# A change to a kernel

A Trainium2 kernel in raw Bass. Each change is traced through the code before it is run; then its result is given, and at the end why.

## The inputs

From the reference program:

~~~python
kernel_name = 'mk_adaln_d2_jaxref_r8_ca90e5'
~~~

The reference program's inputs, by name, type and shape:

~~~text
L0_attn_hidden_states: float32 [8, 256, 128]
L0_attn_Wq: float32 [128, 128]
L0_attn_bq: float32 [128]
L0_attn_Wv: float32 [128, 128]
L0_attn_bv: float32 [128]
L0_attn_anomaly_matrix: float32 [128, 128]
L0_ffn_router_w: float32 [128, 8]
L0_ffn_router_b: float32 [8]
L0_ffn_sw1: float32 [128, 256]
L0_ffn_sb1: float32 [256]
L0_ffn_sw2: float32 [256, 128]
L0_ffn_sb2: float32 [128]
L0_ffn_rw1: float32 [8, 128, 256]
L0_ffn_rb1: float32 [8, 256]
L0_ffn_rw2: float32 [8, 256, 128]
L0_ffn_rb2: float32 [8, 128]
L0_c: float32 [8, 128]
L0_wmod: float32 [128, 768]
L1_attn_Wq: float32 [128, 128]
L1_attn_bq: float32 [128]
L1_attn_Wk: float32 [128, 128]
L1_attn_bk: float32 [128]
L1_attn_Wv: float32 [128, 128]
L1_attn_bv: float32 [128]
L1_attn_temperature: float32 [16, 1, 1]
L1_ffn_gate_w: float32 [8, 128]
L1_ffn_w_gate: float32 [8, 128, 176]
L1_ffn_w_up: float32 [8, 128, 176]
L1_ffn_w_down: float32 [8, 176, 128]
L1_ffn_sw_gate: float32 [128, 176]
L1_ffn_sw_up: float32 [128, 176]
L1_ffn_sw_down: float32 [176, 128]
L1_ffn_shared_gate_w: float32 [1, 128]
L1_c: float32 [8, 128]
L1_wmod: float32 [128, 768]
~~~

## The kernel

This version passes the check below. Parts that the changes do not touch are left out, as marked.

~~~python
from contextlib import ExitStack
import concourse.bass as bass
from concourse import mybir
D = 128
B, S = 8, 256
TOK = B * S
NT = TOK // D
TPB = S // D
NP = B // 2
TPP = NT // NP
PT = TOK // NP
E = 8
H0 = 256
C0 = H0 // D
H1 = 176
F1 = (E + 1) * H1
C1 = -(-F1 // D)
FP = C1 * D
HEADS, DH = 16, 8
HPG = 4
NG = B * HEADS // HPG
GPB = HEADS // HPG
GPP = NG // NP
GT = HPG * DH * 2
KVR = 4
LAG = 4
GR = 4
STEPS0 = (E + 1) * C0
EPS = 1e-5
def two_block_adaln(nc, a, out, scratch):
    fp32, fp32r = mybir.dt.float32, mybir.dt.float32r
    bf16, u32 = mybir.dt.bfloat16, mybir.dt.uint32
    ACT, ALU, AX = mybir.ActivationFunctionType, mybir.AluOpType, mybir.AxisListType
    with ExitStack() as ctx:
        def sb(name, shape, dt=fp32):
            return ctx.enter_context(nc.sbuf_tensor(name, shape, dt))
        def sem(name):
            return ctx.enter_context(nc.semaphore(name))
        X = sb("X", [128, NT, D])
        SC = sb("SC", [128, NT, D])
        AO = SC
        XT = sb("XT", [128, TOK])
        XH = sb("XH", [128, 2, PT], fp32r)
        XL = sb("XL", [128, 2, PT], fp32r)
        qT = sb("qT", [128, TOK])
        with ExitStack() as early:
            def sb_early(name, shape, dt=fp32):
                return early.enter_context(nc.sbuf_tensor(name, shape, dt))
            PR = sb_early("PR", [128, NT, S])
            PRT = sb_early("PRT", [128, B, TPB, S])
            tqT = sb_early("tqT", [128, TOK])
            V = sb_early("V", [128, NT, D])
# ... lines 53 to 55 left out
        EX = sb("EX", [128, 3, HPG, 2 * S])
        VS = sb("VS", [128, 2, GPP, S], fp32r)
        KS = sb("KS", [128, 2, GPP, S], fp32r)
        HH = tqT
# ... lines 60 to 64 left out
        hidf = tmp[:, 2:4, :]
        hidf0 = tmp
        with ExitStack() as first:
            stage0 = first.enter_context(nc.sbuf_tensor("stage0", [128, 2 * STEPS0 * D], fp32))
        with ExitStack() as between:
            EX3 = between.enter_context(nc.sbuf_tensor("EX3", [128, HPG, 2 * S], fp32))
        hidh = sb("hidh", [128, 3, PT], fp32r)
        hidl = sb("hidl", [128, 3, PT], fp32r)
        O = sb("O", [128, 2, GPB, S])
        def ex1(g, j):
            return EX[:, g % 4, j, :] if g % 4 < 3 else EX3[:, j, :]
        stage1 = tmp[:, :, :].rearrange("p r n -> p (r n)")[:, 0:FP]
# ... lines 77 to 84 left out
        WH = sb("WH", [128, 3 * FP], fp32r)
        WL = sb("WL", [128, 3 * FP], fp32r)
        wmod = sb("wmod", [128, 2, 6 * D])
        act_out = wmod[:, :, :].rearrange("p l n -> p (l n)").rearrange("p (r n) -> p r n", r=3)
        cT = sb("cT", [128, 2, B]); scT = sb("scT", [128, 2, B])
        G = sb("G", [128, GR, PT])
# ... lines 91 to 101 left out
        RP = 2 * TPP
# ... lines 103 to 106 left out
        W = sb("W", [128, RP, E + 1]); res = sb("res", [128, RP, E + 1])
        WT = sb("WT", [128, 2, PT])
# ... lines 109 to 114 left out
        P = ctx.enter_context(nc.psum_tensor("P", [128, 8, PT], fp32))
        names = ["ld_c", "ld_i", "ld_mod0", "ld_mod1", "ld_b", "ld_w0", "ld_v0", "ld_up0", "ld_down0", "ld_w1", "ld_r1", "silu_done",
# ... lines 117 to 120 left out
                 "s0_ps", "nm0_ready", "p0_ready", "pt_ps", "pt_sb", "c0_ps", "c0_read", "x0_ready",
                 "w0_high", "w0_low", "zeroed", "stage_loaded", "w1_high", "w1_low",
                 "xh_ready", "xl_ready", "r_ps", "rd_ready", "rex_ready", "w_ready", "wt_ps", "wt_sb",
                 "up_ps", "act_ready", "bc_read", "high_ready", "low_ready", "down_done",
                 "y_sb", "z_ps", "z_read", "g_ps", "u_ps", "gact_ready", "u_read",
                 "q1_ps", "q1_sb", "kv_ps",
                 "kvs_ready", "s1_ps", "nm1_ready", "e1_ready", "rz_ready", "qs_ready", "c1_ps",
# ... lines 128 to 138 left out
        mrow_in = [sem(f"mrow_in{l}") for l in range(2)]
        gate_in = [sem(f"gate_in{r}") for r in range(GR)]
        block = ctx.enter_context(nc.Block())
        def per_partition(v, n):
            return v.rearrange("(p n) -> p n", n=n)
        def tiles(p):
            return range(TPP * p, TPP * p + TPP)
        def half(p):
            return slice(TPP * (p % 2), TPP * (p % 2) + TPP)
        def summed(n):
            return min(n, NP) * STEPS0 + max(n - NP, 0) * C1
        def cols(p):
            return slice(PT * p, PT * p + PT)
        def block0(i):
            return (i + E * C0) % STEPS0
        def experts_of(n):
            i = n % C1
            rows = range(i * D, i * D + D)
            return sorted({min(r // H1, E) for r in rows})
        def gate_loads(q):
            return 1 if q < NP * E else len(experts_of(q - NP * E))
        def gates_loaded(q):
            return 16 * sum(gate_loads(m) for m in range(q % GR, q + 1, GR))
        def gates_used(q):
            return C0 * (q + 1) if q < NP * E else NP * E * C0 + q - NP * E + 1
        N_LD = {"ld_c": 3, "ld_i": 1, "ld_mod0": 1, "ld_mod1": 1, "ld_b": 7, "ld_w0": 3, "ld_v0": 2, "ld_up0": 2, "ld_down0": 2, "ld_w1": 6, "ld_r1": 2}
        @block.sync
        def _(sp):
            def load(dst, src, name):
                sp.dma_start(dst, src).then_inc(s[name], 16)
            def load_x(p):
                sp.dma_start(X[:, TPP * p:TPP * p + TPP, :],
                             a["x"].rearrange("(t p) d -> p t d", p=128)[:, TPP * p:TPP * p + TPP, :]
                             ).then_inc(ld_x[p], 16)
# ... lines 173 to 208 left out
            load(w1q[:, :], a["L1_attn_Wq"], "ld_w1")
            load(w1vk[:, 0:D], a["L1_attn_Wv"], "ld_w1")
            load(w1vk[:, D:2 * D], a["L1_attn_Wk"], "ld_w1")
            load(b1q[:, :], per_partition(a["L1_attn_bq"], 1), "ld_w1")
            load(b1k, a["L1_attn_bk"].partition_broadcast(128), "ld_w1")
            load(temp[:, :], a["tempT"], "ld_w1")
            load(rw1[:, 0:E], a["gate_wT"], "ld_r1")
            load(rw1[:, E:E + 1], a["shared_gateT"], "ld_r1")
            def load_experts_1(w):
                sp.wait_ge(s["zeroed"], w + 1)
                if w < 2:
                    routed, shared = (("L1_ffn_w_gate", "L1_ffn_sw_gate"), ("L1_ffn_w_up", "L1_ffn_sw_up"))[w]
                    sp.dma_start(stage1[:, 0:E * H1].rearrange("p (e i) -> p e i", e=E),
                                 a[routed].rearrange("e d i -> d e i")).then_inc(s["stage_loaded"], 16)
                    sp.dma_start(stage1[:, E * H1:F1], a[shared]).then_inc(s["stage_loaded"], 16)
                else:
                    n = E * H1 // D
                    down = stage1.rearrange("p (c d) -> p c d", d=D)
                    sp.dma_start(down[:, 0:n, :],
                                 a["L1_ffn_w_down"].rearrange("e i d -> (e i) d").rearrange("(c p) d -> p c d", p=128)
                                 ).then_inc(s["stage_loaded"], 16)
                    sp.dma_start(down[:, n, :], a["L1_ffn_sw_down"][0:D, :]).then_inc(s["stage_loaded"], 16)
                    sp.dma_start(down[0:H1 - D, n + 1, :], a["L1_ffn_sw_down"][D:H1, :]
                                 ).then_inc(s["stage_loaded"], 16)
            def gates_store(n):
                sp.wait_ge(s["wt_sb"], n + 1)
                sp.dma_start(scratch["gw"][n, 0:E + n // NP, :], WT[0:E + n // NP, n % 2, :]).then_inc(gw_out, 16)
            def gate_load(q):
                if q < NP * E:
                    n, first = q // E, q % E == 0
                else:
                    n, first = NP + (q - NP * E) // C1, (q - NP * E) % C1 == 0
                if first:
                    sp.wait_ge(gw_out, 16 * (n + 1))
                if q >= GR:
                    sp.wait_ge(s["bc_read"], gates_used(q - GR))
                if q < NP * E:
                    sp.dma_start(G[:, q % GR, :], scratch["gw"][n, q % E, :].partition_broadcast(D)
                                 ).then_inc(gate_in[q % GR], 16)
                    return
                i = (q - NP * E) % C1
                for e in experts_of(q - NP * E):
                    lo = max(e * H1 - i * D, 0)
                    hi = min((e + 1) * H1 - i * D, D) if e < E else D
                    sp.dma_start(G[lo:hi, q % GR, :], scratch["gw"][n, e, :].partition_broadcast(hi - lo)
                                 ).then_inc(gate_in[q % GR], 16)
            def kv_store(p, part=None):
                for t in tiles(p) if part is None else tiles(p)[2 * part:2 * part + 2]:
                    sp.wait_ge(s["kvs_ready"], t + 1)
                    sp.dma_start(scratch["kv"][:, t * D:(t + 1) * D, :].rearrange("o p c -> p o c"),
                                 kvs[:, t % KVR, :, :].bitcast(fp32)).then_inc(kv_out[t % KVR], 16)
# ... lines 260 to 281 left out
            def store_rows(p):
                sp.wait_ge(s["z_read"], NP + p + 1)
                sp.dma_start(out.rearrange("(t p) d -> p t d", p=128)[:, TPP * p:TPP * p + TPP, :],
                             X[:, TPP * p:TPP * p + TPP, :]).then_inc(stored, 16)
# ... lines 286 to 331 left out
        def _(pool):
            nc.gpsimd.memset(ones[:, :], 1.0).then_inc(s["pool_const"], 1)
            nc.gpsimd.memset(mhalf[:, :], -0.5).then_inc(s["pool_const"], 1)
            nc.gpsimd.memset(phalf[:, :], 0.5).then_inc(s["pool_const"], 1)
            nc.gpsimd.memset(db0[:, :], 0.0).then_inc(s["pool_const"], 1)
            nc.gpsimd.memset(WT[:, :, :], 0.0).then_inc(s["wt_clear"], 1)
            pool.wait_ge(s["pool_const"], 4)
            def root(k, p):
                pool.wait_ge(s[f"ve_ready{k}"], p + 1)
                ts = slice(TPP * p, TPP * p + TPP)
                nc.gpsimd.tensor_tensor(rstd[:, k, ts], ve[:, k, ts], mhalf[:, 0:TPP], ALU.pow
                                        ).then_inc(s[f"rstd_ready{k}"], 1)
            def norm(p):
                pool.wait_ge(s["ss_ready"], p + 1)
                ts = slice(TPP * p, TPP * p + TPP)
                nc.gpsimd.tensor_tensor(nrm[:, ts], ss[:, ts], phalf[:, 0:TPP], ALU.pow
                                        ).then_inc(s["nrm_ready"], 1)
            def add_attention0(b):
                pool.wait_ge(s["c0_read"], b + 1)
                ts = slice(TPB * b, TPB * b + TPB)
                nc.gpsimd.tensor_tensor(X[:, ts, :], X[:, ts, :], ctmp[:, b % 2, :, :], ALU.add
                                        ).then_inc(s["x0_ready"], 1)
            def low_input(l, p):
                n = NP * l + p
                pool.wait_ge(s["xh_ready"], n + 1)
                nc.gpsimd.tensor_tensor(XL[:, p % 2, :], XT[:, cols(p)], XH[:, p % 2, :].bitcast(fp32), ALU.subtract
                                        ).then_inc(s["xl_ready"], 1)
            root(0, 0)
            root(0, 1)
            norm(0)
            root(0, 2)
            norm(1)
            root(0, 3)
            norm(2)
            norm(3)
            add_attention0(0)
            add_attention0(1)
            root(1, 0)
            for b in range(2, 4):
                add_attention0(b)
            root(1, 1)
            low_input(0, 0)
            for b in range(4, B):
                add_attention0(b)
            def low_part(u, source):
                pool.wait_ge(s["high_ready"], u + 1)
                if u >= 3:
                    pool.wait_ge(s["down_done"], u - 2)
                nc.gpsimd.tensor_tensor(hidl[:, u % 3, :], source, hidh[:, u % 3, :].bitcast(fp32), ALU.subtract
                                        ).then_inc(s["low_ready"], 1)
            for u in range(NP * STEPS0):
                p, i = divmod(u, STEPS0)
                low_part(u, act_out[:, u % 3, :] if i < C0 else hidf0[:, u % 4, :])
                if p + 1 < NP and i == 4:
                    low_input(0, p + 1)
                if p >= 1 and i == 8:
                    root(2, p - 1)
                if p + 2 < NP and i == 6:
                    root(1, p + 2)
            def clear(w):
                if w == 0:
                    pool.wait_ge(s["down_done"], summed(NP))
                    pool.wait_ge(s["low_ready"], NP * STEPS0)
                else:
                    pool.wait_ge(s["w1_low"], 4 * w)
                if w < 2:
                    nc.gpsimd.memset(stage1[:, F1:FP], 0.0).then_inc(s["zeroed"], 1)
                else:
                    nc.gpsimd.memset(stage1[:, FP - D:FP], 0.0).then_inc(s["zeroed"], 1)
            def split(w, q):
                pool.wait_ge(s["stage_loaded"], 16 * (2, 4, 7)[w])
                c = slice(q * FP // 4, (q + 1) * FP // 4)
                d = slice(w * FP + q * FP // 4, w * FP + (q + 1) * FP // 4)
                nc.gpsimd.tensor_copy(WH[:, d], stage1[:, c]).then_inc(s["w1_high"], 1)
                pool.wait_ge(s["w1_high"], 4 * w + q + 1)
                nc.gpsimd.tensor_tensor(WL[:, d], stage1[:, c], WH[:, d].bitcast(fp32), ALU.subtract
                                        ).then_inc(s["w1_low"], 1)
            def queries(g):
                pool.wait_ge(s["rz_ready"], g + 1)
                pool.wait_ge(s["q1_sb"], g // GPP + 1)
                if g >= 2:
                    pool.wait_ge(s["c1_ps"], g - 1)
                q = qT[:, GT * g:GT * g + GT].rearrange("p (j d h) -> p j d h", j=HPG, d=DH)
                for h in range(2):
                    last = nc.gpsimd.tensor_tensor(
                        qs4[:, g % 2, :, h, :, :],
                        q[:, :, :, h].unsqueeze(2).broadcast_to([128, HPG, HPG, DH]),
                        rz1[:, g % 4, :, h].unsqueeze(2).unsqueeze(3).broadcast_to([128, HPG, HPG, DH]), ALU.mult)
                last.then_inc(s["qs_ready"], 1)
            def attention_residual(b):
                ts = slice(TPB * b, TPB * b + TPB)
                pool.wait_ge(ao_in[b], 16)
                nc.gpsimd.tensor_tensor(AO[:, ts, :], AO[:, ts, :],
                                        mrow1[:, b, :].unsqueeze(1).broadcast_to([128, TPB, D]), ALU.mult
                                        ).then_inc(s["gated"], 1)
                pool.wait_ge(s["gated"], b + 1)
                nc.gpsimd.tensor_tensor(X[:, ts, :], X[:, ts, :], AO[:, ts, :], ALU.add).then_inc(s["x1_ready"], 1)
            clear(0)
            for g in range(NG):
# ... lines 431 to 435 left out
                if g == 8:
                    clear(1)
                if g == 18:
                    clear(2)
                for w, quarters in enumerate(((4, 5, 6, 7), (11, 13, 15, 17), (23, 25, 26, 27))):
                    if g in quarters:
                        split(w, quarters.index(g))
                for p in range(2):
                    i = g - GPP * p
                    if i in (10, 12):
                        attention_residual(2 * p + i // 2 - 5)
                if g in (20, 26):
                    low_input(1, g // 26)
            for n in range(NP * C1):
                p, i = divmod(n, C1)
                low_part(NP * STEPS0 + n, hidf[:, n % 2, :])
                if p == 0 and i in (2, 4, 6, 8):
                    attention_residual(3 + i // 2)
                if p in (1, 2) and i == 3:
                    low_input(1, p + 1)
                if p in (0, 1) and i == 8:
                    root(3, p + 2)
        @block.vector
        def _(dve):
            v = nc.vector
            step = [0]
            def link(ins):
                step[0] += 1
                ins.then_inc(s["v_step"], 1)
                dve.wait_ge(s["v_step"], step[0])
            def guard(dst, gate, tmp):
                v.tensor_scalar(tmp, gate, 0.0, 2.0, ALU.is_ge, ALU.mult)
                link(v.scalar_tensor_tensor(out=gate, in0=gate, scalar=-1.0, in1=gate, op0=ALU.mult, op1=ALU.max))
                link(v.tensor_scalar(gate, gate, 0.25, None, ALU.max))
                return v.scalar_tensor_tensor(out=dst, in0=tmp, scalar=-1.0, in1=gate,
                                              op0=ALU.add, op1=ALU.mult)
            def pair(p):
                return slice(TPP * p, TPP * p + TPP)
            def ln_stats(k, p, half=None):
                ts = {None: tiles(p), 0: tiles(p)[0:2], 1: tiles(p)[2:4]}[half]
                if k == 1:
                    dve.wait_ge(s["x0_ready"], 2 * p + (1 if half == 0 else 2))
                if k == 3:
                    dve.wait_ge(s["x1_ready"], 2 * p + (1 if half == 0 else 2))
                for t in ts:
                    last = v.bn_stats(st[:, t, :], X[:, t, :])
# ... lines 482 to 498 left out
            def router_logits(l, p):
                n, n9, ts = NP * l + p, E + l, half(p)
                dve.wait_ge(s["r_ps"], n + 1)
                R = P[:, MISC, 0:TPP * n9].rearrange("p (t e) -> p t e", e=n9)
# ... lines 503 to 555 left out
            def add_experts(l, p):
                n = NP * l + p
                dve.wait_ge(s["z_ps"], n + 1)
                v.tensor_tensor(X[:, pair(p), :], X[:, pair(p), :],
                                P[:, MISC, :].rearrange("p (t d) -> p t d", d=D), ALU.add
                                ).then_inc(s["z_read"], 1)
                dve.wait_ge(s["z_read"], n + 1)
            def kv_values(t):
                n = t // 2
                dve.wait_ge(s["kv_ps"], n + 1)
                ps = P[:, bank_kv(n), (t % 2) * 2 * D:(t % 2) * 2 * D + 2 * D]
                v.tensor_tensor(kvf[:, t % 2, 0, :], ps[:, 0:D], b1v[:, :], ALU.add)
                link(v.scalar_tensor_tensor(out=kvf[:, t % 2, 1, :], in0=ps[:, D:2 * D],
                                            scalar=temp[:, t % 2:t % 2 + 1], in1=b1kt[:, t % 2, :],
                                            op0=ALU.mult, op1=ALU.add))
            def kv_parts(t):
                if t >= KVR:
                    dve.wait_ge(kv_out[t % KVR], 16 * (t // KVR))
                link(v.tensor_copy(kvs[:, t % KVR, 0:4:2, :], kvf[:, t % 2, :, :]))
                v.tensor_tensor(kvs[:, t % KVR, 1:4:2, :], kvf[:, t % 2, :, :],
                                kvs[:, t % KVR, 0:4:2, :].bitcast(fp32), ALU.subtract
                                ).then_inc(s["kvs_ready"], 1)
            def kv(*ts):
                for t in ts:
                    kv_values(t)
                    kv_parts(t)
            def modulation(k):
                l, m0, m1 = ((0, 0, 2), (0, 2, 6), (1, 0, 6))[k]
                dve.wait_ge(s["mod_ps"], (1, 3, 3)[k])
                v.tensor_copy(mcol[:, l, m0:m1, :],
                              P[:, bank_mod[k], mod_at[k]:mod_at[k] + (m1 - m0) * B].rearrange("p (m b) -> p m b", b=B)
                              ).then_inc(s["mod_sb"], 1)
                dve.wait_ge(s["mod_sb"], k + 1)
                for m in ((1,), (4,), (1, 4))[k]:
                    last = v.tensor_scalar(mcol[:, l, m, :], mcol[:, l, m, :], 1.0, None, ALU.add)
                last.then_inc(s["mod_done"], 1)
                if k >= 1:
                    guard(mcol[:, l, 5, :], mcol[:, l, 5, :], gtmc[:, 0, :]).then_inc(s["gates_ready"], 1)
                    dve.wait_ge(s["gates_ready"], k)
            def gate_rows():
                dve.wait_ge(s["gate_ps"], 1)
                v.tensor_copy(gr[:, :], P[0:B, bank_mod[1], ROWS_AT:ROWS_AT + 2 * D]).then_inc(s["gate_sb"], 1)
                dve.wait_ge(s["gate_sb"], 1)
                guard(gr[:, :], gr[:, :], grt[:, :]).then_inc(s["rows_ready"], 1)
            def squares_sum(p):
                dve.wait_ge(s["ss_ps"], p + 1)
                v.tensor_copy(ss[:, pair(p)], P[:, bank_ss[p], 0:TPP]).then_inc(s["ss_ready"], 1)
# ... lines 603 to 611 left out
            def unit_input(p):
                dve.wait_ge(s["rn_ps"], p + 1)
                v.tensor_tensor(XT[:, cols(p)], XT[:, cols(p)], P[:, bank_rn[p], :], ALU.mult
                                ).then_inc(s["xt_sb0"], 1)
            def values(p):
                dve.wait_ge(s["v0_ps"], p + 1)
                v.tensor_tensor(V[:, pair(p), :],
                                P[:, bank_v0[p], :].rearrange("p (t d) -> p t d", d=D),
                                b0v[:, :].unsqueeze(1).broadcast_to([128, TPP, D]), ALU.add).then_inc(s["v0_sb"], 1)
            def maxima0(b):
                dve.wait_ge(s["s0_ps"], b + 1)
                ts = slice(TPB * b, TPB * b + TPB)
                v.tensor_reduce(nm0[:, ts], P[:, bank_s0(b), :].rearrange("p (i t) -> p i t", i=TPB),
                                AX.X, ALU.max, negate=True).then_inc(s["nm0_ready"], 1)
            def context0(b):
                dve.wait_ge(s["c0_ps"], b + 1)
# ... lines 628 to 639 left out
            def low_weights(n):
                dve.wait_ge(s["w0_high"], n + 1)
                c = slice(4 * D * n, 4 * D * n + 4 * D)
                v.tensor_tensor(WL[:, c], stage0[:, c], WH[:, c].bitcast(fp32), ALU.subtract
                                ).then_inc(s["w0_low"], 1)
            def statistics0(p):
                dve.wait_ge(ld_x[p], 16)
                ln_stats(0, p)
# ... lines 648 to 711 left out
            for u in range(NP * STEPS0):
                p, i = divmod(u, STEPS0)
                if i >= C0:
                    q = p * E + i // C0 - 1
                    dve.wait_ge(gate_in[q % GR], gates_loaded(q))
                    dve.wait_ge(s["act_ready"], u + 1)
                    if u >= 4:
                        dve.wait_ge(s["low_ready"], u - 3)
                    v.tensor_tensor(hidf0[:, u % 4, :], P[:, bank_up(u), :], G[:, q % GR, :],
                                    ALU.mult).then_inc(s["bc_read"], 1)
                if p + 1 < NP:
                    if i == 4:
# ... lines 724 to 749 left out
            def maxima(g, h):
                bank = bank_s1(g, 2 * h)
                dve.wait_ge(s["s1_ps"], HPG * g + 2 * h + 2)
                v.tensor_reduce(nm1[:, g % 4, 2 * h:2 * h + 2, :],
                                P[:, bank:bank + 2, :].rearrange("p j (h s) -> p (j h) s", h=2),
                                AX.X, ALU.max, negate=True).then_inc(s["nm1_ready"], 1)
            def denominators(g):
                dve.wait_ge(s["e1_ready"], HPG * (g + 1))
                if g >= 4:
                    dve.wait_ge(s["qs_ready"], g - 3)
                v.reciprocal(rz1[:, g % 4, :, :], Z1[:, g % 4, :, :]).then_inc(s["rz_ready"], 1)
            def outputs(g):
                b = g // GPB
                dve.wait_ge(s["c1_ps"], g + 1)
                if b >= 2 and g % GPB == 0:
                    dve.wait_ge(ao_out[b - 2], 16 * HPG)
                v.tensor_copy(O[:, b % 2, g % GPB, :], P[:, BANK_C1, 0:S]).then_inc(s["o1_ready"], 1)
# ... lines 767 to 800 left out
                if g in (24, 25, 26):
                    router_weights(1, 0, g - 24)
                if g in (29, 30, 31):
                    router_weights(1, 1, g - 29)
                if g + 1 < NG:
                    maxima(g + 1, 1)
            denominators(NG - 1)
            outputs(NG - 3)
            outputs(NG - 2)
            outputs(NG - 1)
            base = NP * STEPS0
            for n in range(NP * C1):
                p, i = divmod(n, C1)
                dve.wait_ge(s["u_ps"], n + 1)
                dve.wait_ge(s["gact_ready"], n + 1)
                v.tensor_tensor(P[:, bank_u(n), :], act_out[:, n % 3, :], P[:, bank_u(n), :], ALU.mult
                                ).then_inc(s["u_read"], 1)
                dve.wait_ge(s["u_read"], n + 1)
                q = NP * E + n
                dve.wait_ge(gate_in[q % GR], gates_loaded(q))
                if n >= 2:
                    dve.wait_ge(s["low_ready"], base + n - 1)
                v.tensor_tensor(hidf[:, n % 2, :], P[:, bank_u(n), :], G[:, q % GR, :],
                                ALU.mult).then_inc(s["bc_read"], 1)
                if p in (1, 2):
                    if i == 4:
                        router_logits(1, p + 1)
                    if i in (6, 8, 9):
                        router_weights(1, p + 1, (6, 8, 9).index(i))
                if p in (0, 1):
                    if i in (5, 7):
                        ln_stats(3, p + 2, i // 2 - 2)
                    if i in (11, 12):
                        ln_apply(3, p + 2, i - 11)
                if p >= 1:
                    if i == 3:
                        gate_experts(1, p - 1)
                    if i == 7:
# ... lines 839 to 842 left out
        def _(act):
            sc = nc.scalar
            act.wait_ge(s["ld_c"], 16 * N_LD["ld_c"])
            sc.activation(scT[:, :, :], cT[:, :, :], ACT.Silu).then_inc(s["silu_done"], 1)
            act.wait_ge(s["pool_const"], 3)
            sc.activation(warm[:, :], ones[:, 0:1], ACT.Exp)
            def modulate0(p):
                act.wait_ge(s["xt_ps0"], p + 1)
                act.wait_ge(s["mod_done"], 1)
                for h in range(2):
                    b = 2 * p + h
                    last = sc.activation(XT[:, b * S:(b + 1) * S], P[:, bank_xt0[p], h * S:(h + 1) * S],
                                         ACT.Identity, bias=mcol[:, 0, 0, b:b + 1], scale=mcol[:, 0, 1, b:b + 1])
                last.then_inc(s["hh_ready"], 1)
            def squares(p):
                act.wait_ge(s["hh_ready"], 2 * p + 1)
                sc.activation(HH[:, cols(p)], XT[:, cols(p)], ACT.Square).then_inc(s["hh_ready"], 1)
            def high_weights(n):
                c = slice(4 * D * n, 4 * D * n + 4 * D)
                sc.activation(WH[:, c], stage0[:, c], ACT.Copy).then_inc(s["w0_high"], 1)
            def queries0(p):
                act.wait_ge(s["q0_ps"], p + 1)
                sc.activation(qT[:, cols(p)], P[:, bank_q0[p], :], ACT.Identity, bias=b0q[:, :]).then_inc(s["q0_sb"], 1)
            def anomaly_queries(p):
                act.wait_ge(s["tq_ps"], p + 1)
                sc.activation(tqT[:, cols(p)], P[:, bank_tq[p], :], ACT.Copy, scale=D ** -0.5).then_inc(s["tq_sb"], 1)
            def modulate(k, p):
                l, m = ((0, 3), (1, 0), (1, 3))[k - 1]
                act.wait_ge(s[f"xt_ps{k}"], p + 1)
                for h in range(2):
                    b = 2 * p + h
                    last = sc.activation(XT[:, b * S:(b + 1) * S], P[:, MISC, h * S:(h + 1) * S], ACT.Identity,
                                         bias=mcol[:, l, m, b:b + 1], scale=mcol[:, l, m + 1, b:b + 1])
                last.then_inc(s[f"xt_sb{k}"], 1)
            def high_input(l, p):
                act.wait_ge(s[f"xt_sb{(1, 3)[l]}"], p + 1)
                if p >= 2:
                    act.wait_ge(s[("up_ps", "u_ps")[l]], (p - 1) * (STEPS0, C1)[l])
                sc.activation(XH[:, p % 2, :], XT[:, cols(p)], ACT.Copy).then_inc(s["xh_ready"], 1)
            def router_exp(l, p):
                act.wait_ge(s["rd_ready"], NP * l + p + 1)
                sc.activation(ex[:, half(p), 0:E + l], ld[:, half(p), 0:E + l], ACT.Exp).then_inc(s["rex_ready"], 1)
            def weights_out(l, p):
                n, n9 = NP * l + p, E + l
                act.wait_ge(s["wt_clear"], 1)
                act.wait_ge(s["wt_ps"], n + 1)
                sc.activation(WT[0:n9, p % 2, :], P[0:n9, MISC, :], ACT.Copy).then_inc(s["wt_sb"], 1)
            def numerators(b):
                act.wait_ge(s["nm0_ready"], b + 1)
                for i in range(TPB):
                    t = TPB * b + i
                    sc.activation(PR[:, t, :], P[:, bank_s0(b), i * S:(i + 1) * S], ACT.Exp,
                                  bias=nm0[:, t:t + 1], accum_out=Z0[:, t:t + 1]).then_inc(s["p0_ready"], 1)
            def numerators_back(b):
                act.wait_ge(s["pt_ps"], b + 1)
                sc.activation(PRT[:, b, :, :], P[:, bank_pt(b), :].rearrange("p (j q) -> p j q", j=TPB),
                              ACT.Copy).then_inc(s["pt_sb"], 1)
            modulate0(0)
            squares(0)
# ... lines 902 to 935 left out
            numerators_back(4)
            anomaly_queries(3)
            modulate(1, 0)
            numerators(6)
            router_exp(0, 0)
            numerators_back(5)
            high_weights(8)
            high_input(0, 0)
            numerators(7)
            numerators_back(6)
            weights_out(0, 0)
            numerators_back(7)
            def queries_out(p):
                act.wait_ge(s["q1_ps"], p + 1)
                sc.activation(qT[:, cols(p)], P[:, MISC, :], ACT.Identity, bias=b1q[:, :]).then_inc(s["q1_sb"], 1)
            def high_part(u, source):
                if u >= 3:
                    act.wait_ge(s["down_done"], u - 2)
                sc.activation(hidh[:, u % 3, :], source, ACT.Copy).then_inc(s["high_ready"], 1)
            act.wait_ge(s["ld_b"], 16 * N_LD["ld_b"])
            act.wait_ge(s["ld_w1"], 16 * N_LD["ld_w1"])
            def high0(u):
                p, i = divmod(u, STEPS0)
                if i >= C0:
                    act.wait_ge(s["bc_read"], p * E * C0 + i - C0 + 1)
                    high_part(u, hidf0[:, u % 4, :])
                else:
                    act.wait_ge(s["act_ready"], u + 1)
                    high_part(u, act_out[:, u % 3, :])
            for u in range(NP * STEPS0):
                p, i = divmod(u, STEPS0)
                act.wait_ge(s["up_ps"], u + 1)
                e, c = divmod(block0(i), C0)
                if i < C0 and p >= 1:
                    act.wait_ge(s["low_ready"], (p - 1) * STEPS0 + C0)
                sc.activation(act_out[:, u % 3, :] if i < C0 else P[:, bank_up(u), :], P[:, bank_up(u), :], ACT.Gelu,
                              bias=ub0[:, e, c:c + 1]).then_inc(s["act_ready"], 1)
                if u >= 1:
# ... lines 974 to 983 left out
                if p >= 1:
                    if i == 15:
                        modulate(2, p - 1)
                    if i == 16:
                        queries_out(p - 1)
            high0(NP * STEPS0 - 1)
            for g in range(NG):
                for j in range(HPG):
# ... lines 992 to 994 left out
                    for h in range(2):
                        last = sc.activation(ex1(g, j)[:, h * S:(h + 1) * S],
                                             P[:, bank_s1(g, j), h * S:(h + 1) * S],
                                             ACT.Exp, bias=nm1[:, g % 4, j, h:h + 1], accum_out=Z1[:, g % 4, j, h:h + 1])
                    last.then_inc(s["e1_ready"], 1)
                    if j == 1 and g == 7:
                        modulate(2, NP - 1)
                    if j == 1 and g in (22, 28):
                        router_exp(1, g // 28)
                    if j == HPG - 1:
                        if g == 22:
                            queries_out(NP - 1)
                        if g in (19, 25):
                            modulate(3, g // 25)
                            high_input(1, g // 25)
                        if g == 28:
                            weights_out(1, 0)
            base = NP * STEPS0
            def high1(n):
                act.wait_ge(s["bc_read"], NP * E * C0 + n + 1)
                high_part(base + n, hidf[:, n % 2, :])
            for n in range(NP * C1):
                p, i = divmod(n, C1)
                act.wait_ge(s["g_ps"], n + 1)
                if n >= 3:
                    act.wait_ge(s["u_read"], n - 2)
                else:
                    act.wait_ge(s["low_ready"], base)
                sc.activation(act_out[:, n % 3, :], P[:, bank_g(n), :], ACT.Silu).then_inc(s["gact_ready"], 1)
                if n >= 1:
                    high1(n - 1)
                if n == 2:
                    weights_out(1, 1)
                if p in (1, 2):
                    if i == 2:
                        modulate(3, p + 1)
                    if i == 3:
                        high_input(1, p + 1)
                    if i == 5:
                        router_exp(1, p + 1)
                    if i == 11:
                        weights_out(1, p + 1)
            high1(NP * C1 - 1)
        @block.tensor
        def _(pe):
            mm = nc.tensor.matmul
            reader = {}
            def claim(bank, who, value):
                if bank in reader:
                    pe.wait_ge(*reader[bank])
                reader[bank] = (s[who], value)
            def split_mm(bank, w, m, xh, xl, start, stop):
                mm(P[:, bank, :], WH[:, w:w + m], xh, start=start, stop=False)
                mm(P[:, bank, :], WL[:, w:w + m], xh, start=False, stop=False)
                return mm(P[:, bank, :], WH[:, w:w + m], xl, start=False, stop=stop)
            def modulation(k):
                l, m0, m1 = ((0, 0, 2), (0, 2, 6), (1, 0, 6))[k]
                for m in range(m0, m1):
                    at = mod_at[k] + (m - m0) * B
                    last = mm(P[:, bank_mod[k], at:at + B], wmod[:, l, m * D:(m + 1) * D],
                              scT[:, l, :], start=True, stop=True)
                last.then_inc(s["mod_ps"], 1)
                reader[bank_mod[k]] = (s["mod_sb"], min(2 * k, 2) + 1)
            def warm_up(n):
                for _ in range(n):
                    mm(P[:, BANK_WARM, 0:2 * D], ones[:, 0:D // 2].bitcast(bf16), ones[:, :].bitcast(bf16),
                       start=True, stop=True)
            def dense(bank):
                mm(P[:, bank, :], ones[:, 0:D // 2].bitcast(bf16),
                   ones[:, :].bitcast(bf16).unsqueeze(1).broadcast_to([128, 2, 2 * D]), start=True, stop=True)
            def transpose_tokens(k, p, bank):
                pe.wait_ge(s[f"xn_ready{k}"], p + 1)
                claim(bank, f"xt_sb{k}", p + 1)
                for i, t in enumerate(tiles(p)):
                    last = nc.tensor.transpose(P[:, bank, i * D:(i + 1) * D], SC[:, t, :], ident[:, :])
                last.then_inc(s[f"xt_ps{k}"], 1)
            def transpose0(p):
                transpose_tokens(0, p, bank_xt0[p])
                reader[bank_xt0[p]] = (s["hh_ready"], 2 * p + 1)
            def gate_rows():
                for l in range(2):
                    at = ROWS_AT + l * D
                    last = mm(P[0:B, bank_mod[1], at:at + D], scT[:, l, :], wmod[:, l, 2 * D:3 * D],
                              start=True, stop=True)
                last.then_inc(s["gate_ps"], 1)
            def squares_sum(p):
                pe.wait_ge(s["pool_const"], 3)
                pe.wait_ge(s["hh_ready"], 2 * p + 2)
                claim(bank_ss[p], "ss_ready", p + 1)
                for i, t in enumerate(tiles(p)):
                    last = mm(P[:, bank_ss[p], i:i + 1], HH[:, t * D:(t + 1) * D], ones[:, 0:1], start=True, stop=True)
                last.then_inc(s["ss_ps"], 1)
            def norms(p):
                pe.wait_ge(s["dg_ready"], p + 1)
                claim(bank_rn[p], "xt_sb0", p + 1)
                mm(P[:, bank_rn[p], :], ones[:, :], dg[:, p % 2, :, :].rearrange("p t d -> p (t d)"),
                   start=True, stop=True).then_inc(s["rn_ps"], 1)
            def project_q0(p):
                pe.wait_ge(s["xt_sb0"], p + 1)
                claim(bank_q0[p], "q0_sb", p + 1)
                mm(P[:, bank_q0[p], :], w0q[:, :], XT[:, cols(p)], start=True, stop=True).then_inc(s["q0_ps"], 1)
            def project_v0(p):
                claim(bank_v0[p], "v0_sb", p + 1)
                for i, t in enumerate(tiles(p)):
                    last = mm(P[:, bank_v0[p], i * D:(i + 1) * D], XT[:, t * D:(t + 1) * D], w0v[:, :],
                              start=True, stop=True)
                last.then_inc(s["v0_ps"], 1)
            def anomaly_queries(p):
                pe.wait_ge(s["q0_sb"], p + 1)
                claim(bank_tq[p], "tq_sb", p + 1)
                mm(P[:, bank_tq[p], :], w0a[:, :], qT[:, cols(p)], start=True, stop=True).then_inc(s["tq_ps"], 1)
            def scores0(b):
                pe.wait_ge(s["tq_sb"], b // 2 + 1)
                claim(bank_s0(b), "p0_ready", TPB * (b + 1))
                for i in range(TPB):
                    t = TPB * b + i
                    last = mm(P[:, bank_s0(b), i * S:(i + 1) * S], qT[:, t * D:(t + 1) * D],
                              tqT[:, b * S:(b + 1) * S], start=True, stop=True)
                last.then_inc(s["s0_ps"], 1)
            def transpose_numerators(b):
                pe.wait_ge(s["p0_ready"], TPB * (b + 1))
                claim(bank_pt(b), "pt_sb", b + 1)
                for j in range(TPB):
                    for i in range(TPB):
                        last = nc.tensor.transpose(P[:, bank_pt(b), j * S + i * D:j * S + (i + 1) * D],
                                                   PR[:, TPB * b + i, j * D:(j + 1) * D], ident[:, :])
                last.then_inc(s["pt_ps"], 1)
# ... lines 1122 to 1130 left out
            def route(l, p):
                n, n9, k = NP * l + p, E + l, (1, 3)[l]
                pe.wait_ge(s[f"xt_sb{k}"], p + 1)
                claim(MISC, "rd_ready", n + 1)
                for i, t in enumerate(tiles(p)):
                    last = mm(P[:, MISC, i * n9:(i + 1) * n9], XT[:, t * D:(t + 1) * D],
                              (rw0, rw1)[l][:, :], start=True, stop=True)
                last.then_inc(s["r_ps"], 1)
            def weights_back(l, p):
                n, n9 = NP * l + p, E + l
                pe.wait_ge(s["w_ready"], n + 1)
                claim(MISC, "wt_sb", n + 1)
                for i, t in enumerate(tiles(p)):
                    last = nc.tensor.transpose(P[0:n9, MISC, i * D:(i + 1) * D],
                                               W[:, TPP * (p % 2) + i, 0:n9], ident[:, :])
                last.then_inc(s["wt_ps"], 1)
            def tokens_back(l, p):
                n = NP * l + p
                pe.wait_ge(s["y_sb"], n + 1)
                claim(MISC, "z_read", n + 1)
                for i in range(TPP):
                    last = nc.tensor.transpose(P[:, MISC, i * D:(i + 1) * D], yT[:, n % 2, i * D:(i + 1) * D],
                                               ident[:, :])
                last.then_inc(s["z_ps"], 1)
            def project_q(p):
                pe.wait_ge(s["xt_sb2"], p + 1)
                claim(MISC, "q1_sb", p + 1)
                mm(P[:, MISC, :], w1q[:, :], XT[:, cols(p)], start=True, stop=True).then_inc(s["q1_ps"], 1)
            def project_kv(n):
                claim(bank_kv(n), "kvs_ready", 2 * n + 2)
                for i in range(2):
                    t = 2 * n + i
                    last = mm(P[:, bank_kv(n), i * 2 * D:(i + 1) * 2 * D], XT[:, t * D:(t + 1) * D],
                              w1vk[:, :], start=True, stop=True)
                last.then_inc(s["kv_ps"], 1)
# ... lines 1166 to 1232 left out
            context0(7)
            pe.wait_ge(s["w0_low"], -(-STEPS0 // 4))
            pe.wait_ge(s["ld_b"], 16 * N_LD["ld_b"])
            pe.wait_ge(s["ld_w1"], 16 * N_LD["ld_w1"])
            def down0(u):
                p, i = divmod(u, STEPS0)
                if u == 0:
                    pe.wait_ge(s["w0_low"], 2 * STEPS0 // 4)
                if i == 0:
                    claim(bank_y0[p], "y_sb", p + 1)
                pe.wait_ge(s["high_ready"], u + 1)
                pe.wait_ge(s["low_ready"], u + 1)
                last = split_mm(bank_y0[p], (STEPS0 + block0(i)) * D, D, hidh[:, u % 3, :], hidl[:, u % 3, :],
# ... lines 1246 to 1325 left out
                    transpose_tokens(3, g // 24, MISC)
                if g in (20, 26):
                    route(1, g // 26)
                if g == 21:
                    project_q(NP - 1)
                if g == 27:
                    weights_back(1, 0)
            for half in range(2):
                context(NG - 2, half)
            pe.wait_ge(s["w1_low"], 12)
            def gate_up(n):
                p, i = divmod(n, C1)
                if i == 0:
                    pe.wait_ge(s["xl_ready"], NP + p + 1)
                claim(bank_u(n), "bc_read", NP * E * C0 + n + 1)
                split_mm(bank_u(n), FP + i * D, D, XH[:, p % 2, :], XL[:, p % 2, :], True, True).then_inc(s["u_ps"], 1)
                claim(bank_g(n), "gact_ready", n + 1)
                split_mm(bank_g(n), i * D, D, XH[:, p % 2, :], XL[:, p % 2, :], True, True).then_inc(s["g_ps"], 1)
            gate_up(0)
            for half in range(2):
                context(NG - 1, half)
            base = NP * STEPS0
            def down1(n):
                p, i = divmod(n, C1)
                u = base + n
                if i == 0:
                    claim(bank_y1[p], "y_sb", NP + p + 1)
                pe.wait_ge(s["high_ready"], u + 1)
                pe.wait_ge(s["low_ready"], u + 1)
                last = split_mm(bank_y1[p], 2 * FP + i * D, D, hidh[:, u % 3, :], hidl[:, u % 3, :],
                                i == 0, i == C1 - 1)
                last.then_inc(s["down_done"], 1)
            for n in range(NP * C1):
                p, i = divmod(n, C1)
                if n >= 1:
                    gate_up(n)
                if n >= LAG:
                    down1(n - LAG)
                if n == 2:
                    weights_back(1, 1)
                if p in (1, 2):
                    if i == 2:
                        transpose_tokens(3, p + 1, MISC)
                    if i == 4:
                        route(1, p + 1)
                    if i == 11:
                        weights_back(1, p + 1)
                if p >= 1 and i == 7:
                    tokens_back(1, p - 1)
            for n in range(NP * C1 - LAG, NP * C1):
                down1(n)
            tokens_back(1, NP - 1)
# ... lines 1378 to 1385 left out
ROWS_AT = 2 * D
BANK_WARM = 7
MISC = 7
BANK_C1 = 6
bank_y0 = [5, 6, 5, 6]
bank_y1 = [5, 4, 5, 4]
def bank_up(u):
    return u % 4
def bank_kv(n):
    return 4 if n < 2 * NP - 3 else MISC
def bank_s0(b):
    return b % 2
def bank_pt(b):
    return 2 + b % 2
def bank_c0(b):
    return 4 + b % 2
def bank_s1(g, j):
    return 2 * ((2 * g + j // 2) % 3) + j % 2
def bank_g(n):
    return n % 2
def bank_u(n):
    return (2, 6, 3)[n % 3]
_NAMED = ["L0_wmod", "L1_wmod", "L0_attn_anomaly_matrix", "L0_attn_bq", "L0_attn_bv",
# ... lines 1409 to 1412 left out
def kernel(**inputs):
# ... lines 1414 to 1417 left out
    def put(name, array):
        arrays[name] = np.ascontiguousarray(array)
# ... lines 1420 to 1432 left out
    aps = {n: nc.dram_tensor(f"in_{n}", v.shape, mybir.dt.float32, kind="ExternalInput").ap()
           for n, v in arrays.items()}
    out = nc.dram_tensor("out", (TOK, D), mybir.dt.float32, kind="ExternalOutput").ap()
    scratch = {"kv": nc.dram_tensor("kv_parts", (4, TOK, D), mybir.dt.float32, kind="Internal").ap(),
               "gr": nc.dram_tensor("gate_cols", (2, B, D), mybir.dt.float32, kind="Internal").ap(),
               "gw": nc.dram_tensor("gate_rows", (2 * NP, E + 1, PT), mybir.dt.float32, kind="Internal").ap(),
               "ao": nc.dram_tensor("attention_rows", (TOK, D), mybir.dt.float32, kind="Internal").ap()}
# ... lines 1440 to 1443 left out
~~~

## The check

Each version is built for the chip and then run in the instruction-level simulator with its race detector on. The run must end, and the outputs must be finite and agree with the reference within bounds. A version can fail by a data race, a semaphore race, a deadlock, NaN or inf, wrong values, a read of memory that it has not written, or a refusal by the build. The simulator fills memory that was never written with NaN and refuses most reads of bytes that still belong to an earlier tile.

## Change 1, to the kernel above

~~~diff
--- before.py
+++ after.py
@@ -16,6 +16,7 @@
 F1 = (E + 1) * H1
 C1 = -(-F1 // D)
 FP = C1 * D
+REST = F1 - FP + D
 HEADS, DH = 16, 8
 HPG = 4
 NG = B * HEADS // HPG
@@ -151,6 +152,8 @@
             return slice(PT * p, PT * p + PT)
         def block0(i):
             return (i + E * C0) % STEPS0
+        def rows1(n):
+            return slice(D // 2, D // 2 + REST) if n % C1 == C1 - 1 else slice(0, D)
         def experts_of(n):
             i = n % C1
             rows = range(i * D, i * D + D)
@@ -221,6 +224,9 @@
                     sp.dma_start(stage1[:, 0:E * H1].rearrange("p (e i) -> p e i", e=E),
                                  a[routed].rearrange("e d i -> d e i")).then_inc(s["stage_loaded"], 16)
                     sp.dma_start(stage1[:, E * H1:F1], a[shared]).then_inc(s["stage_loaded"], 16)
+                    if w == 0:
+                        sp.dma_start(stage1[:, FP - D // 2:FP - D // 2 + REST], a["L1_ffn_sw_up"][:, H1 - REST:H1]
+                                     ).then_inc(s["stage_loaded"], 16)
                 else:
                     n = E * H1 // D
                     down = stage1.rearrange("p (c d) -> p c d", d=D)
@@ -228,7 +234,7 @@
                                  a["L1_ffn_w_down"].rearrange("e i d -> (e i) d").rearrange("(c p) d -> p c d", p=128)
                                  ).then_inc(s["stage_loaded"], 16)
                     sp.dma_start(down[:, n, :], a["L1_ffn_sw_down"][0:D, :]).then_inc(s["stage_loaded"], 16)
-                    sp.dma_start(down[0:H1 - D, n + 1, :], a["L1_ffn_sw_down"][D:H1, :]
+                    sp.dma_start(down[D // 2:D // 2 + REST, n + 1, :], a["L1_ffn_sw_down"][H1 - REST:H1, :]
                                  ).then_inc(s["stage_loaded"], 16)
             def gates_store(n):
                 sp.wait_ge(s["wt_sb"], n + 1)
@@ -399,7 +405,7 @@
                 else:
                     nc.gpsimd.memset(stage1[:, FP - D:FP], 0.0).then_inc(s["zeroed"], 1)
             def split(w, q):
-                pool.wait_ge(s["stage_loaded"], 16 * (2, 4, 7)[w])
+                pool.wait_ge(s["stage_loaded"], 16 * (3, 5, 8)[w])
                 c = slice(q * FP // 4, (q + 1) * FP // 4)
                 d = slice(w * FP + q * FP // 4, w * FP + (q + 1) * FP // 4)
                 nc.gpsimd.tensor_copy(WH[:, d], stage1[:, c]).then_inc(s["w1_high"], 1)
@@ -813,14 +819,15 @@
                 p, i = divmod(n, C1)
                 dve.wait_ge(s["u_ps"], n + 1)
                 dve.wait_ge(s["gact_ready"], n + 1)
-                v.tensor_tensor(P[:, bank_u(n), :], act_out[:, n % 3, :], P[:, bank_u(n), :], ALU.mult
+                k = rows1(n)
+                v.tensor_tensor(P[k, bank_u(n), :], act_out[k, n % 3, :], P[k, bank_u(n), :], ALU.mult
                                 ).then_inc(s["u_read"], 1)
                 dve.wait_ge(s["u_read"], n + 1)
                 q = NP * E + n
                 dve.wait_ge(gate_in[q % GR], gates_loaded(q))
                 if n >= 2:
                     dve.wait_ge(s["low_ready"], base + n - 1)
-                v.tensor_tensor(hidf[:, n % 2, :], P[:, bank_u(n), :], G[:, q % GR, :],
+                v.tensor_tensor(hidf[k, n % 2, :], P[k, bank_u(n), :], G[k, q % GR, :],
                                 ALU.mult).then_inc(s["bc_read"], 1)
                 if p in (1, 2):
                     if i == 4:
@@ -948,10 +955,10 @@
             def queries_out(p):
                 act.wait_ge(s["q1_ps"], p + 1)
                 sc.activation(qT[:, cols(p)], P[:, MISC, :], ACT.Identity, bias=b1q[:, :]).then_inc(s["q1_sb"], 1)
-            def high_part(u, source):
+            def high_part(u, source, k=slice(0, D)):
                 if u >= 3:
                     act.wait_ge(s["down_done"], u - 2)
-                sc.activation(hidh[:, u % 3, :], source, ACT.Copy).then_inc(s["high_ready"], 1)
+                sc.activation(hidh[k, u % 3, :], source[k], ACT.Copy).then_inc(s["high_ready"], 1)
             act.wait_ge(s["ld_b"], 16 * N_LD["ld_b"])
             act.wait_ge(s["ld_w1"], 16 * N_LD["ld_w1"])
             def high0(u):
@@ -1012,15 +1019,22 @@
             base = NP * STEPS0
             def high1(n):
                 act.wait_ge(s["bc_read"], NP * E * C0 + n + 1)
-                high_part(base + n, hidf[:, n % 2, :])
+                high_part(base + n, hidf[:, n % 2, :], rows1(n))
             for n in range(NP * C1):
                 p, i = divmod(n, C1)
-                act.wait_ge(s["g_ps"], n + 1)
+                if i == C1 - 1:
+                    act.wait_ge(s["u_ps"], n + 1)
+                else:
+                    act.wait_ge(s["g_ps"], n - p + 1)
                 if n >= 3:
                     act.wait_ge(s["u_read"], n - 2)
                 else:
                     act.wait_ge(s["low_ready"], base)
-                sc.activation(act_out[:, n % 3, :], P[:, bank_g(n), :], ACT.Silu).then_inc(s["gact_ready"], 1)
+                if i == C1 - 1:
+                    sc.activation(act_out[rows1(n), n % 3, :], P[0:REST, bank_u(n), :], ACT.Silu
+                                  ).then_inc(s["gact_ready"], 1)
+                else:
+                    sc.activation(act_out[:, n % 3, :], P[:, bank_g(n), :], ACT.Silu).then_inc(s["gact_ready"], 1)
                 if n >= 1:
                     high1(n - 1)
                 if n == 2:
@@ -1043,10 +1057,10 @@
                 if bank in reader:
                     pe.wait_ge(*reader[bank])
                 reader[bank] = (s[who], value)
-            def split_mm(bank, w, m, xh, xl, start, stop):
-                mm(P[:, bank, :], WH[:, w:w + m], xh, start=start, stop=False)
-                mm(P[:, bank, :], WL[:, w:w + m], xh, start=False, stop=False)
-                return mm(P[:, bank, :], WH[:, w:w + m], xl, start=False, stop=stop)
+            def split_mm(bank, w, m, xh, xl, start, stop, k=slice(0, D)):
+                mm(P[:, bank, :], WH[k, w:w + m], xh, start=start, stop=False)
+                mm(P[:, bank, :], WL[k, w:w + m], xh, start=False, stop=False)
+                return mm(P[:, bank, :], WH[k, w:w + m], xl, start=False, stop=stop)
             def modulation(k):
                 l, m0, m1 = ((0, 0, 2), (0, 2, 6), (1, 0, 6))[k]
                 for m in range(m0, m1):
@@ -1338,6 +1352,9 @@
                 if i == 0:
                     pe.wait_ge(s["xl_ready"], NP + p + 1)
                 claim(bank_u(n), "bc_read", NP * E * C0 + n + 1)
+                if i == C1 - 1:
+                    split_mm(bank_u(n), i * D, D, XH[:, p % 2, :], XL[:, p % 2, :], True, True).then_inc(s["u_ps"], 1)
+                    return
                 split_mm(bank_u(n), FP + i * D, D, XH[:, p % 2, :], XL[:, p % 2, :], True, True).then_inc(s["u_ps"], 1)
                 claim(bank_g(n), "gact_ready", n + 1)
                 split_mm(bank_g(n), i * D, D, XH[:, p % 2, :], XL[:, p % 2, :], True, True).then_inc(s["g_ps"], 1)
@@ -1352,8 +1369,9 @@
                     claim(bank_y1[p], "y_sb", NP + p + 1)
                 pe.wait_ge(s["high_ready"], u + 1)
                 pe.wait_ge(s["low_ready"], u + 1)
-                last = split_mm(bank_y1[p], 2 * FP + i * D, D, hidh[:, u % 3, :], hidl[:, u % 3, :],
-                                i == 0, i == C1 - 1)
+                k = rows1(n)
+                last = split_mm(bank_y1[p], 2 * FP + i * D, D, hidh[k, u % 3, :], hidl[k, u % 3, :],
+                                i == 0, i == C1 - 1, k)
                 last.then_inc(s["down_done"], 1)
             for n in range(NP * C1):
                 p, i = divmod(n, C1)
~~~

### Trace

1. The diff in order.
 - Constants: `REST = F1 - FP + D`. F1 = 1584, C1 = 13 and FP = 1664, so REST = 48.
 - `rows1(n)`: slice 64:112 for the last chunk of a pair (i = 12), else 0:128.
 - sync, w = 0: a third DMA into `stage1[:, 1600:1648]` from `L1_ffn_sw_up[:, 128:176]`, +16 on `stage_loaded`.
 - sync, w = 2: the tail of the down weights moves from partitions 0:48 to 64:112 of chunk 12.
 - `split`: thresholds 3, 5, 8 in units of 16.
 - vector: both products restricted to rows k.
 - `high_part`: rows k of `hidh` and of the source.
 - scalar loop: at i = 12 it waits on `u_ps`, reads `P[0:48, bank_u(n)]` and writes `act_out[64:112]`; otherwise it waits for `g_ps` at n - p + 1.
 - `split_mm`: argument k on the stationary operand.
 - `gate_up`: at i = 12 one product into `bank_u`, with no gate bank.
 - `down1`: contraction over rows k.

2. Weights, first stage. `clear(0)` zeroes `stage1[:, F1:FP]`, columns 1584..1663, and raises `zeroed`. The loader waits `zeroed` >= 1, so the new DMA follows the memset. The three DMAs write 0:1408, 1408:1584 and 1600:1648, which are disjoint. Chunk 12 is columns 1536:1664. Its local columns 0:48 hold shared gate units 128..175, 48:64 are zero, 64:112 hold the up units 128..175, and 112:128 are zero. `sw_up` is the [128, 176] array already loaded whole as `a[shared]`, so the slice is in range.

3. Load counts. w = 0 gives 3 increments, w = 1 gives 2 (the extra DMA sits under `if w == 0`), and w = 2 gives 3: totals 3, 5, 8. `split` waits for 48, 80, 128. Can a later stage's increments fill an earlier threshold? Stage w loads only after `zeroed` w + 1. `clear(w)` waits `w1_low` 4w, which needs all four splits of the earlier stage, hence its threshold. That wait also orders the memset behind every read of the earlier contents. The counts hold.

4. Down weights. `clear(2)` zeroes columns 1536:1664, which is `down[:, 12, :]`, on all partitions. n = 1408 / 128 = 11. The DMA to `down[64:112, 12, :]` takes rows H1 - REST = 128 to 176: 48 rows on each side. Partition 64 + j holds hidden unit 128 + j, the same order as the up columns at local 64 + j.

5. Combined matmul at n = 12. `gate_up(12)` claims `bank_u(12)` = 2 and issues three matmuls from WH/WL columns 1536:1664. PSUM partitions 0:48 are the gate and 64:112 the up values. `u_ps` becomes 13. Then it returns. Is a gate-bank claim lost? Bank 0 was claimed at n = 10 with `gact_ready` 11; n = 14 next claims it and waits for that value. n = 13 takes bank 1, whose reader is n = 11 with `gact_ready` 12. Each bank still waits for its true last reader.

6. `g_ps` arithmetic. Before n = 13p + i, the number of gate products is 12p + i = n - p. At n = 0 the wait is 1. At n = 11 it is 12. At n = 13 it is 13, delivered by `gate_up(13)`. At n = 50 (p = 3, i = 11) it is 48, the total 4 * 12. For n = 51 the wait is `u_ps` >= 52, the last increment. No wait exceeds its supply. The tensor queue depends on `bc_read` of chunk n - 3 as before, so no cycle appears.

7. Scalar read of the shared bank. Input is `P[0:48, 2]`, output `act_out[64:112, 0]` at n = 12. Input and output start on different quadrants, with 48 partitions each; 64 + 48 stays within 128. The Trainium skill does not give a rule that these two starts must agree; both lie on 32-partition boundaries. For a collision, VectorE or TensorE would have to be in bank 2 at the same time. Its chunk 11 uses bank 3, and its chunk 12 waits `gact_ready` 13, raised by this activation. TensorE rewrites bank 2 at n = 15 after `bc_read` for chunk 12, which follows that wait. The three users are serialized.

8. `act_out` slot. n = 12 writes slot 0 after `u_read` >= 10, so the reader of n = 9 has finished. Rows outside 64:112 keep old data, and VectorE reads only `act_out[k]`.

9. Vector products. `P[64:112]` = `act_out[64:112]` * `P[64:112]`: one SBUF and one PSUM input, so the limit of one PSUM tensor input holds. The second takes P and G at the same start. Are G rows 64:112 loaded? `experts_of(12)` is {8}, lo = 0 and hi = D, so the whole of G carries the shared gate. Rows 64:112 get the right weight.

10. Is the partly written `hidf` read whole? `low_part` still uses `hidf[:, n % 2, :]` and `hidh[:, u % 3, :]` on all rows. At n = 12 the other rows of `hidf` slot 0 come from n = 10. base = 4 * 18 = 72, so u = 84 and `hidh` slot 0 was written whole at u = 81. The bytes are written and finite, and their writes are ordered through `high_ready`. The surplus `hidl` rows are finite and unused, because `down1` reads only `hidl[k]`. At the other end, n = 51 has `hidf` slot 1 from n = 49 and u = 123, slot 0 from 120. VectorE overwrites `hidf` at n = 14 after `low_ready` base + 13, past this read. ScalarE rewrites `hidh` slot 0 at u = 87 after `down_done` 85, which itself needed `low_ready` 85.

11. `high_part` with `source[k]`: the source is two-dimensional, and a slice on dim 0 leaves the columns. For `high0` k is 0:128, so that path is unchanged.

12. Contraction over 64:112. Stationary `WH[64:112, ...]` and moving `hidh[64:112]` share start 64, a legal row position in the Trainium skill's TensorE page; K = 48 fits the two row groups from 64, and M = 128 writes the same bank as before. That page's PSUM companion warns that different row tiles must not write one bank at once. Can this happen? The earlier matmuls into `bank_y1[p]` span all 128 rows and so use these row groups too; the three new ones share one row position and cannot run side by side. MATMULs start and complete in program order. The accumulation starts at i = 0 and is not restarted, so the partial sum is kept.

13. `XH` reuse. `high_input(1, p)` for p >= 2 waits `u_ps` >= (p - 1) * 13. For p = 2 that is 13, now the final read of pair 0's XH in `gate_up`. XL is rewritten after `xh_ready`. The left-out `gate_experts` lines are not printed and none of the shown edits alters `down_done` or `y_sb`.

14. Weighing. No fault was found in counts, order, rows or initialized bytes. The riskiest new access is the ScalarE read of `P[0:48, bank_u(n)]`, closed by `act.wait_ge(s["u_ps"], n + 1)` before it and `dve.wait_ge(s["gact_ready"], n + 1)` after it. Some doubt remains over operand rules for the partition-shifted activation and the 48-row fp32r matmul. The forecast is a pass.

Verdict before the run: it passes the check (chance of passing: 86 in 100).

### Result

The version passed the check. It also gave the right result on a Trainium2 chip.

## Why change 1 passed

A near version failed with a data race:

~~~text
RaceCondition: Serialization hazard (Pool instruction with Q7 core 4 reading SBUF partitions 64-79 then Pool instruction with Q7 core 0 reading SBUF partitions 64-79): the earlier instruction is Pool instruction #234 and engine Pool is only synchronized with Pool instructions through #233 when the current instruction issues; two Q7 cores both reading, or both writing, the same 16 SBUF partitions at the same time can corrupt data and hang the Pool engine (seen on trn2 hardware). Make the Pool engine wait for the earlier instruction's completion before it issues the current one.
Earlier instruction:
[cut]
~~~

From that version to this one:

~~~diff
--- before.py
+++ after.py
@@ -380,9 +380,9 @@
             for b in range(4, B):
                 add_attention0(b)
-            def low_part(u, source, k=slice(0, D)):
+            def low_part(u, source):
                 pool.wait_ge(s["high_ready"], u + 1)
                 if u >= 3:
                     pool.wait_ge(s["down_done"], u - 2)
-                nc.gpsimd.tensor_tensor(hidl[k, u % 3, :], source[k], hidh[k, u % 3, :].bitcast(fp32), ALU.subtract
+                nc.gpsimd.tensor_tensor(hidl[:, u % 3, :], source, hidh[:, u % 3, :].bitcast(fp32), ALU.subtract
                                         ).then_inc(s["low_ready"], 1)
             for u in range(NP * STEPS0):
@@ -455,5 +455,5 @@
             for n in range(NP * C1):
                 p, i = divmod(n, C1)
-                low_part(NP * STEPS0 + n, hidf[:, n % 2, :], rows1(n))
+                low_part(NP * STEPS0 + n, hidf[:, n % 2, :])
                 if p == 0 and i in (2, 4, 6, 8):
                     attention_residual(3 + i // 2)
~~~

The place most easily broken was the residual subtraction on Pool. Change 1 cuts the vector products, the scalar writes and the down contraction on the last chunk to rows 64:112, but leaves `low_part` whole: `nc.gpsimd.tensor_tensor(hidl[:, u % 3, :], source, hidh[:, u % 3, :].bitcast(fp32), ALU.subtract`. Every operand starts at partition 0, so each Q7 core keeps the same 16 partitions from one Pool instruction to the next.

The near version passed `rows1(n)` to `low_part`, so `k` was 64:112 on the last chunk. The rule comes from the message: cores are counted from the operand's start, so core 0 then reads partitions 64-79, which core 4 reads in a full-height instruction. Two cores both reading, or both writing, the same 16 partitions need a completion wait or an explicit drain between the instructions. Pool was synchronized only through #233 when the earlier one was #234. The message's visible part does not name the code lines, but the two versions differ only in the slice of `low_part`: the sliced `low_part` is the later instruction, with core 0 on 64-79, and the earlier one, with core 4 there, starts at partition 0. `pool.wait_ge(s["high_ready"], u + 1)` waits on ScalarE, not on Pool's previous instruction.

The whole-height form is safe in its data too: the rows outside 64:112 hold finite values from chunks n - 2 (`hidf`) and u - 3 (`hidh`), and `down1` reads only `hidl[k]`.

The trace in hindsight. Step 10 decided it: it kept `low_part` on all rows and showed the unsliced rows written, ordered and unused. It treated that only as a question of stale bytes; the Q7 core mapping, the reason the full height matters, is absent, and step 14 ranks the ScalarE read of `P[0:48, bank_u(n)]` as riskiest instead.



The result settles the doubts of step 14: the partition-shifted activation and the 48-row matmul passed in the simulator and gave the right result on the chip. Step 13 set aside the left-out `gate_experts` lines; nothing rested on them.

To carry over. When a change narrows work to a partition slice that starts above 0, check whether any Pool instruction is narrowed with it: its Q7 cores count from the operand's start, so it needs a completion wait on a neighbouring Pool instruction whose different cores touch the same partitions.
